# A change to a kernel

A Trainium2 kernel in raw Bass for eight cores. Each change is traced through the code before it is run; then its result is given, and at the end why.

## The inputs

From the reference program:

~~~python
kernel_name = 'mk_adaln_d2_jaxref_r8_92a024'
~~~

The reference program's inputs, by name, type and shape, before any split over the cores:

~~~text
L0_attn_x: float32 [2, 1024, 256]
L0_attn_W_DKV: float32 [256, 64]
L0_attn_b_DKV: float32 [64]
L0_attn_W_DQ: float32 [256, 64]
L0_attn_b_DQ: float32 [64]
L0_attn_W_UK: float32 [64, 256]
L0_attn_b_UK: float32 [256]
L0_attn_W_UV: float32 [64, 256]
L0_attn_b_UV: float32 [256]
L0_attn_W_UQ: float32 [64, 256]
L0_attn_b_UQ: float32 [256]
L0_attn_W_KR: float32 [256, 16]
L0_attn_b_KR: float32 [16]
L0_attn_W_QR: float32 [256, 16]
L0_attn_b_QR: float32 [16]
L0_attn_W_O: float32 [256, 256]
L0_attn_b_O: float32 [256]
L0_ffn_gate_w: float32 [32, 256]
L0_ffn_w_gate: float32 [32, 256, 96]
L0_ffn_w_up: float32 [32, 256, 96]
L0_ffn_w_down: float32 [32, 96, 256]
L0_c: float32 [2, 256]
L0_wmod: float32 [256, 1536]
L1_attn_wq: float32 [256, 256]
L1_attn_bq: float32 [256]
L1_attn_wk: float32 [256, 256]
L1_attn_bk: float32 [256]
L1_attn_wv: float32 [256, 256]
L1_attn_bv: float32 [256]
L1_attn_wo: float32 [256, 256]
L1_attn_bo: float32 [256]
L1_ffn_w_gate: float32 [256, 8]
L1_ffn_w_gate_up: float32 [8, 256, 256]
L1_ffn_w_down: float32 [8, 128, 256]
L1_ffn_w_sh_gate_up: float32 [256, 1024]
L1_ffn_w_sh_down: float32 [512, 256]
L1_c: float32 [2, 256]
L1_wmod: float32 [256, 1536]
~~~

## The kernel

This version passes the check below. Parts that the changes do not touch are left out, as marked.

~~~python
from contextlib import ExitStack
import numpy as np
import concourse.bass as bass
from concourse import mybir
F32 = mybir.dt.float32
I32 = mybir.dt.int32
F16 = mybir.dt.float16
BF16 = mybir.dt.bfloat16
ALU = mybir.AluOpType
ACT = mybir.ActivationFunctionType
AX = mybir.AxisListType
CORES = 8
P = 128
B, S, D = 2, 1024, 256
OWN = B * S // CORES
NT, NO = S // P, OWN // P
CH = 512
NC, CT = S // CH, CH // P
KT = D // P
H, DH = 16, 16
G, HG = 4, 4
LAT = 64
LK = LAT + DH + 1
QK = 2 * DH
# ... lines 25 to 28 left out
NSH = ISH // P
WT = 3 * D
VH = DH + 1
VW = H * VH + 16
KVW = D + 2 * (P + 1)
EPS = 1e-5
ROOT_BITS = 0x5F3759DF - (1 << 22) - (1 << 31)
SHIFT_A, SCALE_A, SHIFT_B, SCALE_B = range(4)
HALVES = 2 * G
STEPS = HALVES * NT
UNITS = CT * HG
MAXIMA = HALVES * UNITS
ROW_AT = 6
AFTER = {15: [("project", 1, 1), ("project", 2, 0)], 18: [("project", 2, 1)],
         31: [("project", 3, 0), ("project", 3, 1)]}
AHEAD = 3
BY_TABLE = 4
BKV_AT, WO_AT, ONES_AT = 7, 12, 9
FIRST, RATE = 7 * HG - 2, 11
PAIRS0, PAIRS1 = NF0 // 2, NF1 // 2 + 1
FREED = [(g + 1) * 2 * HG * S // (4 * WT) for g in range(G)]
def build(nc, a, out):
    with ExitStack() as ctx:
        def sb(name, shape, dt=F32):
            return ctx.enter_context(nc.sbuf_tensor(name, shape, dt))
        def sem(name):
            return ctx.enter_context(nc.semaphore(name))
        psum = ctx.enter_context(nc.psum_tensor("psum", [P, 8 * 512], F32))
        bank = [psum[:, i * 512:(i + 1) * 512] for i in range(8)]
        O_ST = 0
        O_SRCK = O_ST + 2 * G * HG * S * 2
        O_V = O_SRCK + G * 2 * S * 2
        O_CTX = O_V + NT * VW * 4
        O_UP = O_CTX + G * S * 4
        O_W1 = NF0 * 2 * WT * 2
        O_HT = max(O_UP + 2048, O_W1 + (NF1 + 2) * 2 * WT * 2)
        O_XH = O_HT + KT * S * 4
        O_ACT = O_XH + 2 * CT * D * 4
        ARENA = O_ACT + 3 * 2 * CH * 4
        arena = sb("arena", [P, ARENA // 4])
        def part(off, n, dt=F32):
            v = arena[:, off // 4:off // 4 + n * (4 if dt == F32 else 2) // 4]
            return v if dt == F32 else v.bitcast(dt)
# ... lines 72 to 84 left out
        RP = 3 * H
# ... lines 86 to 128 left out
        routing_d = nc.dram_tensor("routing_d", (NC, E0, CH), F32).ap()
# ... lines 130 to 135 left out
        m16 = sb("m16", [P, 2, UNITS], F16)
        mpart = sb("mpart", [P, 2, NC, UNITS], F16)
        prob, rest = sb("prob", [P, CT, E0 + 8]), sb("rest", [P, CT, E0 + 8])
        prob3 = sb("prob3", [P, CT, 3 * E0], BF16)
        sums = sb("sums", [P, NC, 64])
        sparts = sb("sparts", [P, NC, 3, 64], BF16)
        qT = wsel[:, 0:KT * OWN].rearrange("p (k t) -> p k t", k=KT)
        rT = wt_place[0:RP, S // 2:S].bitcast(BF16).rearrange("p (q t) -> p q t", q=2)
        up16 = [z.bitcast(F16).rearrange("p (h n) -> p h n", h=2) for z in (
            part(O_UP, G * P)[0:LK], wt_place[0:LK, S // 2:S // 2 + G * P],
            small[0:LK, c0 + S + 2 * G * P + D:c0 + S + 2 * G * P + 2 * D])]
# ... lines 147 to 165 left out
        def o_tok(n, k):
            return tmpa[:, n * D + k * P:n * D + (k + 1) * P]
        KV_BANK = (4, 5, 2, 3)
        def kv_psum(t0, n):
            b = KV_BANK[t0]
            return psum[:, b * 512:(b + n) * 512].rearrange("p (t n) -> p t n", t=n)
        def kv_tile(n):
            return (kv1 if n // CT else kv0)[:, n % CT]
        def key_pair(k):
            return kv0[:, 2 * k:2 * k + 2, 0:D], hT[:, k, CH:2 * CH].rearrange("p (t d) -> p t d", t=2)
        def key_and_query(g, i, k):
            a16 = arena[i * QK:(i + 1) * QK, :].bitcast(F16)
            key = O_SRCK // 2 + (2 * g + (0, 1, 0)[k]) * S
            apart = O_CTX // 2 + (2 * g + (1, 1, 0)[k]) * S - key
            return a16[:, key:key + 2 * apart].rearrange("p (o n) -> p o n", o=2)[:, :, 0:S]
        def ctx_cols(g, lo, n):
            off = (O_CTX + g * 4 * S) // 4 + lo
            return arena[:, off:off + n]
# ... lines 184 to 188 left out
        ld_mod = [sem(f"ld_mod{l}") for l in range(3)]
        ld_x = [sem(f"ld_x{c}") for c in range(NC)]
        zeros_ready, gps_ready, gate_raw = sem("zeros_ready"), sem("gps_ready"), sem("gate_raw")
        ones_ready = sem("ones_ready")
# ... lines 193 to 197 left out
        ln_var, ln_sd, xh_ready, tr_done, hT_ready, h32_ready, hhi_ready, hlo_ready = (
            sem("ln_var"), sem("ln_sd"), sem("xh_ready"), sem("tr_done"), sem("hT_ready"),
            sem("h32_ready"), sem("hhi_ready"), sem("hlo_ready"))
        latps_ready, lat_ready, lat_hi, lat_lo, up_split, up_ready, hi_done, lowps_ready, lo_done, vps_ready, v_done, pool_init = (
            sem("latps_ready"), sem("lat_ready"), sem("lat_hi"), sem("lat_lo"), sem("up_split"), sem("up_ready"),
            sem("hi_done"), sem("lowps_ready"), sem("lo_done"), sem("vps_ready"), sem("v_done"), sem("pool_init"))
        stack_ld = [sem(f"stack_ld{g}") for g in range(G)]
        max_ready, max_free, m_ready, mps_ready, mT_ready, mrow_ld = (
            sem("max_ready"), sem("max_free"), sem("m_ready"), sem("mps_ready"), sem("mT_ready"), sem("mrow_ld"))
        s_ready, exp_done, pv_done, pv_copied = sem("s_ready"), sem("exp_done"), sem("pv_done"), sem("pv_copied")
        ld_sums, rsum_ready, ld_rT, rb_ready, norm_done, wos_ready, op_ready, x_new = (
            [sem(f"ld_sums{c}") for c in range(NC)], sem("rsum_ready"), [sem(f"ld_rT{c}") for c in range(NC)],
            sem("rb_ready"), sem("norm_done"), sem("wos_ready"), sem("op_ready"), sem("x_new"))
        lg_ready, lgs_ready, e_ready, route_ready, wtr_done, wT_ready = (
# ... lines 212 to 224 left out
        def halves_before(n, c):
            return KT * (piece(n, c) - NC)
        PIECES = ((0, 0), (0, 1), (1, 0), (1, 1), (2, 0), (2, 1), (2, 2), (3, 0))
        def piece(n, c):
            return PIECES.index((n, c))
        def tiles(n, c):
            return CT if n < 2 or (n, c) == (2, 0) else NO
        def first_tile(n, c):
            return CT + NO * (c - 1) if n == 2 and c else CT * c
        def tiles_through(n, c):
            return sum(tiles(*at) for at in PIECES[:piece(n, c) + 1])
        def tr_bank(n, c, k):
            if n == 1:
                return 6 + k if c else 4 + k
            if n == 2:
                return 6 + k
            return 2 * c + k
        def tr_out(n, c, k):
            at = NO * P if (n, c) == (2, 2) else 0
            return bank[tr_bank(n, c, k)][:, at:at + tiles(n, c) * P]
        def score_slot(h, r, i):
            return h * 32 + r * HG + i + (h + 1) + (1 if r > ROW_AT and h < HALVES - 1 else 0)
        def row_slot(h):
            return 0 if h == 0 else (h - 1) * 32 + (ROW_AT + 1) * HG + h
# ... lines 249 to 252 left out
        BEFORE = slots.index(("maximum", UNITS))
        SLOTS_FIRST = slots.index(("maximum", 2 * UNITS)) - BEFORE
        def slots_after(n, i):
            def taken(m):
                first = min(m, FIRST)
                return min(BEFORE + first * SLOTS_FIRST // FIRST + (m - first) * RATE // (5 * HG), len(slots))
            of_step = range(taken(n * HG), taken((n + 1) * HG))
            return {0: of_step[0:1], 3: of_step[1:2], HG: of_step[2:]}.get(i, ())
        def in_step(n):
            return any(slots_after(n, i) for i in range(HG + 1))
        def unit(u):
            kh, rest_ = divmod(u, UNITS // NC)
            return kh, rest_ // 2, rest_ % 2
        SIDE_A, SIDE_B = psum[:, 0:1024], psum[:, 1024:2048]
        def pair(e):
            return psum[:, (4 + 2 * (e % 2)) * 512:(6 + 2 * (e % 2)) * 512]
        LOADS = 3 * HG * 16
# ... lines 270 to 274 left out
        def _(sp):
# ... lines 276 to 288 left out
            def load_stack(g, k):
                for i in range(HG):
                    sp.dma_start(stacks[k * QK:(k + 1) * QK, g, :, i, :],
                                 key_and_query(g, i, k)).then_inc(stack_ld[g], 16)
            def load_sums(c):
                sp.wait_ge(pv_copied, G * (c + 1))
                for g in range(G):
                    sp.dma_start(sums[32 * g:32 * (g + 1), c, :],
                                 ctx_cols(g, c * CH, CH)[DH:P:32, :]).then_inc(ld_sums[c], 16)
            def load_reciprocals(c):
                sp.wait_ge(rsum_ready, c + 1)
                for k in range(3):
                    sp.dma_start(rT[k * H:(k + 1) * H, c, :], sparts[:, c, k, :]).then_inc(ld_rT[c], 16)
# ... lines 302 to 317 left out
            def load_max_row(h):
                q, g = divmod(h, G)
                sp.wait_ge(mT_ready, h + 1)
                sp.dma_start(qst[96:97, g, :, q * CH:(q + 1) * CH], mT).then_inc(mrow_ld, 16)
# ... lines 322 to 329 left out
            def write_routing(c):
                sp.wait_ge(wT_ready, 2 + c)
                sp.dma_start(routing_d[c], wT[c]).then_inc(st_routing, 16)
                sp.wait_ge(st_routing, 16 * (c + 1))
            write_routing(0)
            for tau in range(BY_TABLE, NC * NF0):
                c, j = divmod(tau, NF0)
                if tau == BY_TABLE + AHEAD:
# ... lines 338 to 343 left out
                if tau == NF0 + WO_AT:
                    sp.wait_ge(moe[0]["down_done"], NF0 + W0_BELOW)
                    for dst, s_ in ((wo1[:, :, :], a["wo1"]), (bo1, a["bo1"])):
                        sp.dma_start(dst, s_).then_inc(ld_l1, 16)
                if tau >= BY_TABLE + AHEAD:
                    sp.wait_ge(moe[0]["wgu_done"], tau - AHEAD + 1)
# ... lines 350 to 359 left out
        def _(pool):
# ... lines 361 to 366 left out
            for k in range(3):
                v.tensor_copy(up16[k][:, 0, :], up32[k]).then_inc(up_split, 1)
                pool.wait_ge(up_split, 2 * k + 1)
                v.tensor_tensor(up16[k][:, 1, :], up32[k], up16[k][:, 0, :], ALU.subtract).then_inc(up_split, 1)
            pool.wait_ge(ld_ident, 16)
            v.tensor_scalar(minus16[:, :], ident[:, :], -1.0, None, ALU.mult)
# ... lines 373 to 381 left out
            pool.dma_start(kst[96:97, 0:2, :, :].rearrange("o g i t -> o g (i t)"),
                           a["minus"].bitcast(F16).unsqueeze(0)).then_inc(ld_minus[0], 16)
            pool.wait_ge(latps_ready, 2 * NC)
            pool.dma_start(selB, a["selB"]).then_inc(ld_selB, 16)
            pool.wait_ge(gate_raw, 2)
# ... lines 387 to 406 left out
            def load_pair(n):
                if n < 2:
                    pool.wait_ge(vps_ready, NT)
                    pool.wait_ge(lat_ready, 2 * NC)
                else:
                    pool.wait_ge(w_split, n - 1)
                src = a["w_moe0"][:, n, :] if n < PAIRS0 else a["w_moe1"][:, n - PAIRS0, :]
                pool.dma_start(stage[:, n % 2, :], src).then_inc(ld_stage[n % 2], 16)
# ... lines 415 to 448 left out
        def _(act):
# ... lines 450 to 452 left out
            def modulation(l, kind, k):
                return mod[:, l, 2 * kind + k:2 * kind + k + 1]
            def for_latents(c):
                for k in range(KT):
                    act.wait_ge(tr_done, KT * c + k + 1)
                    nc.scalar.activation(hT[:, k, c * CH:(c + 1) * CH], bank[tr_bank(0, c, k)], ACT.Identity,
                                         bias=modulation(0, SHIFT_A, k),
                                         scale=modulation(0, SCALE_A, k)).then_inc(hT_ready, 1)
            def high_halves(n, c, ks=range(KT)):
                l, kind = n // 2, (SCALE_A, SHIFT_A) if n % 2 == 0 else (SCALE_B, SHIFT_B)
                w, lo = tiles(n, c) * P, first_tile(n, c) * P
                for k in ks:
                    act.wait_ge(tr_done, KT * piece(n, c) + k + 1)
                    if k:
                        act.wait_ge(h32_ready, halves_before(n, c) + k)
                    nc.scalar.activation(hhi[:, k, lo:lo + w], tr_out(n, c, k), ACT.Identity,
                                         bias=modulation(l, kind[1], k),
                                         scale=modulation(l, kind[0], k)).then_inc(hhi_ready, 1)
            def norm_sd(n, c):
                t0 = first_tile(n, c)
                t1 = t0 + tiles(n, c)
                act.wait_ge(ln_var, piece(n, c) + 1)
                nc.scalar.activation(sd[:, t0:t1], mv[:, t0:t1, 1], ACT.Sqrt, bias=eps[:, :]).then_inc(ln_sd, 1)
            def lat_cast(c, s_):
                act.wait_ge(lat_ready, 2 * c + s_ + 1)
                nc.scalar.activation(lat16[:, c, s_, 0, :], lat[:, c, s_, :], ACT.Copy).then_inc(lat_hi, 1)
            norm_sd(0, 0)
            act.wait_ge(mod_ready, 1)
            for_latents(0)
            norm_sd(0, 1)
            lat_cast(0, 0)
            for_latents(1)
            lat_cast(0, 1)
            nc.scalar.activation(red[:, 0, 0:1], eps[:, :], ACT.Exp)
            lat_cast(1, 0)
            lat_cast(1, 1)
            def project_high(ps, g, c):
                for o, dst in enumerate((srcq, srck)):
                    act.wait_ge(up_ready, 2 * (2 * g + c) + o + 1)
                    nc.scalar.activation(dst[:, g, 0, c * CH:(c + 1) * CH], ps[:, o * CH:(o + 1) * CH],
                                         ACT.Copy).then_inc(hi_done, 1)
            def project_low(ps, g, c):
                for o, dst in enumerate((srcq, srck)):
                    act.wait_ge(lowps_ready, 2 * (2 * g + c) + o + 1)
                    nc.scalar.activation(dst[:, g, 1, c * CH:(c + 1) * CH], ps[:, o * CH:(o + 1) * CH],
                                         ACT.Copy).then_inc(lo_done, 1)
            def empty_slot(e):
                kind, *at = slots[e]
                if kind == "project":
                    project_high(pair(e), *at)
            def copy_values(ps, j):
                act.wait_ge(pool_init, 1)
                for t in range(CT):
                    act.wait_ge(vps_ready, CT * j + (2 if t < 2 else 4))
                    vt = vals[:, j * CT + t, 0:H * VH].rearrange("p (h e) -> p h e", h=H)
                    nc.scalar.activation(vt[:, :, 0:DH], ps[:, t * D:(t + 1) * D].rearrange("p (h e) -> p h e", h=H),
                                         ACT.Copy).then_inc(v_done, 1)
            def max_row(h):
                act.wait_ge(mps_ready, h + 1)
                if h:
                    act.wait_ge(mrow_ld, h * 16)
                else:
                    act.wait_ge(latps_ready, 2 * NC)
                nc.scalar.activation(mT, bank[row_slot(h) % 3][0:HG, 0:CH // 2].bitcast(F16),
                                     ACT.Copy).then_inc(mT_ready, 1)
                q, g = divmod(h, G)
                if h < 2:
                    act.wait_ge(mT_ready, h + 1)
                    act.dma_start(qst[96:97, g, :, q * CH:(q + 1) * CH], mT).then_inc(mrow_ld, 16)
            def copy_context(h):
                q, g = divmod(h, G)
                act.wait_ge(pv_done, (h + 1) * NT)
                act.wait_ge(stack_ld[g], LOADS)
                nc.scalar.activation(ctx_cols(g, q * CH, CH), bank[3], ACT.Copy).then_inc(pv_copied, 1)
            def router_exp(n, n_exp, nt):
                act.wait_ge(lgs_ready, n + 1)
                nc.scalar.activation(prob[:, 0:nt, 0:n_exp], prob[:, 0:nt, 0:n_exp], ACT.Exp).then_inc(e_ready, 1)
            def routing_rows(c):
                act.wait_ge(wtr_done, 2 + c)
                if c:
                    act.wait_ge(moe[0]["wb_ready"], BY_TABLE)
                nc.scalar.activation(wT[c], bank[7 if c else 6][0:E0, 0:CH], ACT.Copy).then_inc(wT_ready, 1)
            def router_out(n, n_exp, lo, nt):
                act.wait_ge(wtr_done, 1 if n == 0 else 4)
                if n == 2:
                    act.wait_ge(st_routing, NC * 16)
                nc.scalar.activation(w3T[0:3 * n_exp, lo:lo + nt * P],
                                     bank[7][0:3 * n_exp, 0:nt * P // 2].bitcast(BF16), ACT.Copy).then_inc(wT_ready, 1)
            project_high(SIDE_A, 0, 0)
            project_high(SIDE_B, 0, 1)
            project_low(SIDE_A, 0, 0)
            project_low(SIDE_B, 0, 1)
            copy_values(SIDE_A, 0)
            project_high(SIDE_B, 1, 0)
            copy_values(SIDE_A, 1)
            project_low(SIDE_B, 1, 0)
            act.wait_ge(modps_ready, 2)
            nc.scalar.activation(mod_rows, bank[2][0:3 * 32, :], ACT.Copy).then_inc(row_copied, 1)
            for l in range(2):
                act.wait_ge(gps_ready, l + 1)
                nc.scalar.activation(gate[:, l].rearrange("p a d -> p (a d)"), bank[(3, 1)[l]],
                                     ACT.Copy).then_inc(gate_raw, 1)
            max_row(0)
            for e in range(UNITS, BEFORE):
                empty_slot(e)
            act.wait_ge(lat_lo, 2 * NC)
            for n in range(STEPS):
                h, r = divmod(n, NT)
                if n >= 2:
                    act.wait_ge(pv_done, n - 1)
                for i in range(HG):
                    act.wait_ge(s_ready, n * HG + i + 1)
                    nc.scalar.activation(probs[:, r % 2, i, :], bank[score_slot(h, r, i) % 3], ACT.Exp,
                                         scale=DH ** -0.5).then_inc(exp_done, 1)
                    for e in slots_after(n, i):
                        empty_slot(e)
                    if n == TR0 + 1 and i == 0:
# ... lines 570 to 581 left out
            def key_exp(k):
                keys, place = key_pair(k)
                act.wait_ge(kv_done, 2 * (k + 1))
                nc.scalar.activation(place, keys, ACT.Exp).then_inc(ek_ready, 1)
            def query_features(k):
                act.wait_ge(qps_ready, 1)
                z = bank[7][:, k * OWN:(k + 1) * OWN]
                nc.scalar.activation(qT[:, k, :], z, ACT.Relu, bias=bq[:, k:k + 1])
                nc.scalar.activation(tmpc[:, k, :], z, ACT.Exp, bias=bq[:, k:k + 1]).then_inc(eq_ready, 1)
            def experts(l, nf, n_chunks, w):
                s = moe[l]
                def cast(tau):
                    act.wait_ge(s["wgu_done"], tau + 1)
                    if tau >= 4:
                        act.wait_ge(s["down_done"], tau - 3)
                    nc.scalar.activation(ahi[:, tau % 4, 0:w], wgu[:, tau % 2, 0:w],
                                         ACT.Copy).then_inc(s["hi_ready"], 1)
# ... lines 599 to 630 left out
                cast(n_chunks * nf - 1)
            experts(0, NF0, NC, CH)
            norm_sd(2, 1)
            high_halves(2, 1, (0,))
# ... lines 635 to 655 left out
        def _(pe):
            mm = nc.tensor.matmul
            def modulate(at, n):
                l, m = divmod(n, 8)
                for k in range(KT):
                    ins = mm(at, wmod[:, l, k, m * P:(m + 1) * P], sc[:, k, l:l + 1],
                             start=(k == 0), stop=(k == KT - 1))
                return ins
            def norm_tr(n, c):
                pe.wait_ge(xh_ready, tiles_through(n, c))
                for k in range(KT):
                    for t in range(tiles(n, c)):
                        m = first_tile(n, c) + t
                        ins = nc.tensor.transpose(tr_out(n, c, k)[:, t * P:(t + 1) * P],
                                                  xh[:, m // CT, m % CT, k * P:(k + 1) * P], ident[:, :])
                    ins.then_inc(tr_done, 1)
            def latent(c, s_):
                for k in range(KT):
                    ins = mm(bank[4 + 2 * c + s_][0:LK, :], wd[:, k, s_ * LK:(s_ + 1) * LK],
                             hT[:, k, c * CH:(c + 1) * CH], start=(k == 0), stop=(k == KT - 1))
                ins.then_inc(latps_ready, 1)
            PASSES = ((0, 0), (0, 1), (1, 0))
            def project_half(ps, g, c, s_):
                for o, (hs, hm) in enumerate(PASSES):
                    ins = mm(ps[:, s_ * CH:(s_ + 1) * CH], up16[s_][:, hs, g * P:(g + 1) * P],
                             lat16[:, c, s_, hm, :], start=(o == 0), stop=(o == 2))
                ins.then_inc(up_ready, 1)
            def project(ps, g, c):
                for s_ in range(2):
                    project_half(ps, g, c, s_)
            def project_less_high(ps, g, c):
                for s_, src in enumerate((srcq, srck)):
                    pe.wait_ge(hi_done, 2 * (2 * g + c) + s_ + 1)
                    mm(ps[:, s_ * CH:(s_ + 1) * CH], minus16[:, :], src[:, g, 0, c * CH:(c + 1) * CH], start=False,
                       stop=True, skip_group_check=True).then_inc(lowps_ready, 1)
            def project_values(ps, j, ts):
                for t in ts:
                    for o, (hs, hm) in enumerate(PASSES):
                        ins = mm(ps[:, t * D:(t + 1) * D], lat16[:, j, 1, hs, t * P:(t + 1) * P], up16[2][:, hm, :],
                                 start=(o == 0), stop=(o == 2))
                    ins.then_inc(vps_ready, 1)
            def modulate_rows(k):
                for n in range(3):
                    l, o = divmod(n + 1, 2)
                    ins = mm(bank[2][32 * n:32 * n + 32, :], scb[:, k, l, 0:32],
                             wmod[:, l, k, o * 2 * D:(o + 1) * 2 * D], start=(k == 0), stop=(k == KT - 1))
                if k == KT - 1:
                    ins.then_inc(modps_ready, 1)
            def modulate_gate(l, k):
                ins = mm(bank[(3, 1)[l]], scb[:, k, l, :], wmod[:, l, k, 4 * D:6 * D], start=(k == 0),
                         stop=(k == KT - 1))
                if k == KT - 1:
                    ins.then_inc(gps_ready, 1)
            def maximum(ps, m):
                h, u = divmod(m, UNITS)
                (q, g), (kh, t, j) = divmod(h, G), unit(u)
                if u % (UNITS // NC) == 0 and q == 0:
                    pe.wait_ge(hi_done, 4 * g + 2 * (kh + 1))
                for o in range(2):
                    rows = slice((2 * j + o) * QK, (2 * j + o + 1) * QK)
                    ins = mm(ps[:, o * CH:(o + 1) * CH], srcq[rows, g, 0, q * CH + t * P:q * CH + (t + 1) * P],
                             srck[rows, g, 0, kh * CH:(kh + 1) * CH], start=True, stop=True)
                ins.then_inc(max_ready, 1)
            def fill_slot(e):
                if e >= 2:
                    kind, *at = slots[e - 2]
                    if kind == "project":
                        pe.wait_ge(lo_done, 2 * (2 * at[0] + at[1] + 1))
                    else:
                        pe.wait_ge(max_free, at[0] + 1)
                kind, *at = slots[e]
                if kind == "project":
                    project(pair(e), *at)
                else:
                    maximum(pair(e), *at)
            def keep_clock(operand, b, n):
                for _ in range(n):
                    mm(bank[b], operand[:, 0:P], operand[:, 0:CH], start=True, stop=True)
            pe.wait_ge(zeros_ready, 1)
            keep_clock(hhi[:, 0, :], 7, 26)
            pe.wait_ge(sc_ready, 1)
            pe.wait_ge(ld_mod[0], 16)
            for m in range(4):
                ins = modulate(bank[6][:, m:m + 1], m)
            ins.then_inc(modps_ready, 1)
            pe.wait_ge(ld_ident, 16)
            norm_tr(0, 0)
            keep_clock(hhi[:, 0, :], 7, 6)
            pe.wait_ge(ld_wd, 16)
            pe.wait_ge(hT_ready, KT)
            latent(0, 0)
            norm_tr(0, 1)
            latent(0, 1)
            pe.wait_ge(hT_ready, KT * NC)
            for s_ in range(2):
                latent(1, s_)
            def free_slot(slot):
                if slot < 3:
                    return
                old = slot - 3
                rows = [h for h in range(HALVES) if row_slot(h) <= old]
                if row_slot(rows[-1]) == old:
                    pe.wait_ge(mT_ready, len(rows))
                else:
                    pe.wait_ge(exp_done, old + 1 - len(rows))
            def max_transposes(h):
                slot = row_slot(h)
                free_slot(slot)
                pe.wait_ge(m_ready, h + 1)
                for t in range(CT):
                    ins = nc.tensor.transpose(bank[slot % 3][0:HG, t * P // 2:(t + 1) * P // 2].bitcast(F16),
                                              m16[:, h % 2, t * HG:(t + 1) * HG], id16[:, :])
                ins.then_inc(mps_ready, 1)
            def score(h, r, i):
                q, g = divmod(h, G)
                slot = score_slot(h, r, i)
                free_slot(slot)
                if r == 0 and i == 0:
                    if q == 0:
                        pe.wait_ge(stack_ld[g], LOADS)
                    pe.wait_ge(mrow_ld, 16 * (h + 1))
                mm(bank[slot % 3], kst[0:97, g, i, r * P:(r + 1) * P], qst[0:97, g, i, q * CH:(q + 1) * CH],
                   start=True, stop=True).then_inc(s_ready, 1)
# ... lines 779 to 781 left out
                pe.wait_ge(exp_done, HG * (n + 1))
                if n == 0:
                    pe.wait_ge(v_done, NT)
                if r == 0 and h:
                    pe.wait_ge(pv_copied, h)
                for i in range(HG):
                    c = (g * HG + i) * VH
                    ins = mm(bank[3][32 * i:32 * i + 32, :], vals[:, r, c:c + 32], probs[:, r % 2, i, :],
                             start=(r == 0), stop=(r == NT - 1))
                ins.then_inc(pv_done, 1)
            def spread(c, g, b):
                mm(bank[b], selB[:, g * P:(g + 1) * P], rT[:, c, :], start=True, stop=True).then_inc(rb_ready, 1)
            def out_proj(n, b):
                for g in range(G):
                    ins = mm(bank[b][:, 0:D], ctx_cols(g, n * P, P), wos[:, g, :], start=(g == 0), stop=(g == G - 1))
                ins.then_inc(op_ready, 1)
            def logits(n, c, gw, n_exp, b, part=0, parts=1):
                pe.wait_ge(h32_ready, halves_before(n, c) + KT)
                per = tiles(n, c) // parts
                for t in range(part * per, (part + 1) * per):
                    m = first_tile(n, c) + t
                    for k in range(KT):
                        ins = mm(bank[b][:, t * n_exp:(t + 1) * n_exp], hT[:, k, m * P:(m + 1) * P], gw[:, k, :],
                                 start=(k == 0), stop=(k == KT - 1))
                if part == parts - 1:
                    ins.then_inc(lg_ready, 1)
            pe.wait_ge(up_split, 6)
            pe.wait_ge(lat_lo, 2)
            project(SIDE_A, 0, 0)
            pe.wait_ge(lat_lo, 2 * NC - 1)
            project_half(SIDE_B, 0, 1, 0)
            pe.wait_ge(lat_lo, 2 * NC)
            project_half(SIDE_B, 0, 1, 1)
            for m in range(UNITS):
                fill_slot(m)
                if m == 1:
                    pe.wait_ge(const_ready, 1)
                    project_less_high(SIDE_A, 0, 0)
                    project_less_high(SIDE_B, 0, 1)
                if m == 2:
                    pe.wait_ge(lo_done, 2)
                    project_values(SIDE_A, 0, (0, 1))
                if m == 3:
                    project_values(SIDE_A, 0, (2, 3))
                if m in (4, 5):
                    pe.wait_ge(lo_done, 4)
                    project_half(SIDE_B, 1, 0, m - 4)
                if m == 6:
                    pe.wait_ge(v_done, CT)
                    project_values(SIDE_A, 1, (0, 1))
                if m == 7:
                    project_values(SIDE_A, 1, (2, 3))
                if m == 8:
                    project_less_high(SIDE_B, 1, 0)
                if m in (9, 10):
                    if m == 9:
                        pe.wait_ge(lo_done, 6)
                        pe.wait_ge(scb_ready, 1)
                        pe.wait_ge(ld_mod[1], 16)
                        pe.wait_ge(ld_mod[2], 16)
                    modulate_rows(m - 9)
                if m == 11:
                    keep_clock(up16[0][:, 0, :], 3, 2)
                if m in (12, 13):
                    modulate_gate(0, m - 12)
                if m in (14, 15):
                    pe.wait_ge(v_done, NT)
                    modulate_gate(1, m - 14)
            max_transposes(0)
            for e in range(UNITS, BEFORE):
                fill_slot(e)
            pe.wait_ge(gate_raw, 2)
            keep_clock(up16[0][:, 0, :], 3, 3)
            def router(n, n_exp, nt):
                pe.wait_ge(route_ready, n + 1)
                for t in range(nt):
                    ins = nc.tensor.transpose(bank[7][0:3 * n_exp, t * P // 2:(t + 1) * P // 2].bitcast(BF16),
                                              prob3[:, t, 0:3 * n_exp], idb16[:, :])
                ins.then_inc(wtr_done, 1)
            def router_rows(c):
                pe.wait_ge(route_ready, c + 1)
                for t in range(CT):
                    ins = nc.tensor.transpose(bank[7 if c else 6][0:E0, t * P:(t + 1) * P], prob[:, t, 0:E0],
                                              ident[:, :])
                ins.then_inc(wtr_done, 1)
            for n in range(STEPS):
                h, r = divmod(n, NT)
                if n == 0:
                    pe.wait_ge(ld_minus[0], 16)
                if n == 2 * NT:
                    pe.wait_ge(ld_minus[1], 16)
                for i in range(HG):
                    score(h, r, i)
                    if n == 0:
                        keep_clock(up16[0][:, 0, :], 3, 2)
                    for e in slots_after(n, i):
                        fill_slot(e)
# ... lines 879 to 907 left out
            def biases(b):
                mm(bank[b], ident[:, :], bkv[:, :], start=True, stop=False)
            def keys_values(n, b):
                for o, (k, wh, h) in enumerate(terms1):
                    ins = mm(bank[b], h[:, k, n * P:(n + 1) * P], W1[:, NF1 + k, wh, 0:2 * D],
                             start=(n < CT and o == 0), stop=(o == len(terms1) - 1))
                ins.then_inc(kvps_ready, 1)
            def queries(b):
                for m in range(KT):
                    for o, (k, wh, h) in enumerate(terms1):
                        ins = mm(bank[b][:, m * OWN:(m + 1) * OWN],
                                 W1[:, NF1 + k, wh, 2 * D + m * P:2 * D + (m + 1) * P],
                                 h[:, k, 0:OWN], start=(o == 0), stop=(o == len(terms1) - 1))
                ins.then_inc(qps_ready, 1)
            def keys_values_sum(n0, n1):
                for n in range(n0, n1):
                    for hh in range(2):
                        o = D + hh * (P + 1)
                        ins = mm(bank[hh][:, 0:P + 1], kv_tile(n)[:, hh * P:(hh + 1) * P], kv_tile(n)[:, o:o + P + 1],
                                 start=(n == 0), stop=(n == NT - 1))
                        if n == NT - 1:
                            ins.then_inc(kvb_ps, 1)
            def experts(l, W, nf, n_chunks, w):
# ... lines 931 to 997 left out
                def next_layer(j):
# ... lines 999 to 1001 left out
                    if 0 <= n < CT:
                        if n == 0:
                            pe.wait_ge(hlo_ready, KT * (NC + 1))
                            pe.wait_ge(w_split, PAIRS0 + PAIRS1)
                        if n >= 2:
# ... lines 1007 to 1039 left out
            pe.wait_ge(exp_done, STEPS * HG)
            experts(0, W0, NF0, NC, CH)
            pe.wait_ge(ld_bkv, 16)
            pe.wait_ge(moe[0]["a_ready"], NC * NF0)
            for t in range(CT):
                biases(KV_BANK[t])
            pe.wait_ge(q_ready, KT)
            norm_tr(2, 1)
            pe.wait_ge(moe[0]["y_read"], NC * CT // 2)
            pe.wait_ge(k_ready, 2)
            keys_values_sum(0, CT)
# ... lines 1051 to 1057 left out
            for done, (n0, n1) in enumerate(((CT, CT + 2), (CT + 2, CT + 3), (CT + 3, CT + 4))):
                pe.wait_ge(k_ready, 2 + done + 1)
                keys_values_sum(n0, n1)
                if done == 0:
                    keep_clock(W1[:, 0, 0, :], 6, 3)
            for hh in range(2):
                pe.wait_ge(kvb_ready, hh + 1)
# ... lines 1065 to 1075 left out
            for n in range(NO):
# ... lines 1077 to 1080 left out
                ins.then_inc(op_ready, 1)
            keep_clock(W1[:, 0, 0, :], 2, 12)
            norm_tr(3, 0)
            pe.wait_ge(x_new, 2 * NT + NO)
# ... lines 1085 to 1087 left out
        def _(dve):
            v = nc.vector
            own = [0]
            def step(ins):
                own[0] += 1
                ins.then_inc(dve_self, 1)
                dve.wait_ge(dve_self, own[0])
            v.memset(hhi[:, 0, :], 0.0).then_inc(zeros_ready, 1)
            step(v.memset(eps[:, :], EPS))
            def stats(n, c):
                t0 = first_tile(n, c)
                t1 = t0 + tiles(n, c)
                for t in range(t0, t1):
                    ins = v.bn_stats(st6[:, t, :], x[:, t, :])
                step(ins)
                for t in range(t0, t1):
                    ins = v.bn_aggr(mv[:, t, :], st6[:, t, :])
                ins.then_inc(ln_var, 1)
                if (n, c) == (1, 0):
                    dve.wait_ge(ln_var, piece(n, c) + 1)
            def inverse_root(cols):
                half, y, t = sd[:, cols], rs[:, cols], st6[:, cols, 0]
                step(v.tensor_scalar(half, mv[:, cols, 1], EPS, 0.5, ALU.add, ALU.mult))
                step(v.tensor_scalar(y.bitcast(I32), half.bitcast(I32), -0.5, float(ROOT_BITS), ALU.mult, ALU.add))
                for _ in range(3):
                    step(v.tensor_tensor(t, y, y, ALU.mult))
                    step(v.tensor_tensor(t, t, half, ALU.mult))
                    step(v.scalar_tensor_tensor(y, t, 1.5, y, ALU.subtract, ALU.mult))
            def xhat(n, c):
                t0 = first_tile(n, c)
                cols = slice(t0, t0 + tiles(n, c))
                if (n, c) == (1, 0):
                    inverse_root(cols)
                else:
                    dve.wait_ge(ln_sd, piece(n, c) + 1 - (1 if n else 0))
                    step(v.reciprocal(rs[:, cols], sd[:, cols]))
                for m in range(t0, t0 + tiles(n, c)):
                    v.tensor_scalar(xh[:, m // CT, m % CT, :], x[:, m, :], mv[:, m, 0:1], rs[:, m:m + 1], ALU.subtract,
                                    ALU.mult).then_inc(xh_ready, 1)
            def one_more(n0, n1):
                cols = mod[:, :, :].rearrange("p l m -> p (l m)")[:, 4 * n0:4 * n1]
                scale = cols.rearrange("p (n s k) -> p n s k", s=2, k=KT)[:, :, 1, :]
                v.tensor_scalar(scale, scale, 1.0, None, ALU.add).then_inc(mod_ready, 1)
            def latent(c, s_):
                dve.wait_ge(latps_ready, 2 * c + s_ + 1)
                v.scalar_tensor_tensor(lat[:, c, s_, :], bank[4 + 2 * c + s_][0:LK, :], b81[0:LK, s_:s_ + 1],
                                       pe81[:, c * CH:(c + 1) * CH], ALU.add, ALU.mult).then_inc(lat_ready, 1)
            def latent_low(c, s_):
                dve.wait_ge(lat_hi, 2 * c + s_ + 1)
                v.tensor_tensor(lat16[:, c, s_, 1, :], lat[:, c, s_, :], lat16[:, c, s_, 0, :],
                                ALU.subtract).then_inc(lat_lo, 1)
            def empty_slot(e):
                kind, *at = slots[e]
                ps = pair(e)
                if kind == "project":
                    g, c = at
                    cols = slice(c * CH, (c + 1) * CH)
                    for o, dst in enumerate((srcq, srck)):
                        dve.wait_ge(hi_done, 2 * (2 * g + c) + o + 1)
                        v.tensor_tensor(dst[:, g, 1, cols], ps[:, o * CH:(o + 1) * CH], dst[:, g, 0, cols],
                                        ALU.subtract).then_inc(lo_done, 1)
                elif kind == "maximum":
                    h, u = divmod(at[0], UNITS)
                    kh, t, j = unit(u)
                    dve.wait_ge(max_ready, at[0] + 1)
                    if u == 0 and h >= 2:
                        dve.wait_ge(mps_ready, h - 1)
                    v.tensor_reduce(mpart[:, h % 2, kh, t * HG + 2 * j:t * HG + 2 * j + 2],
                                    ps.rearrange("p (o s) -> p o s", o=2), AX.X, ALU.max).then_inc(max_free, 1)
                    if u == UNITS - 1:
                        dve.wait_ge(max_free, UNITS * (h + 1))
                        v.tensor_tensor(m16[:, h % 2, :], mpart[:, h % 2, 0, :], mpart[:, h % 2, 1, :],
                                        ALU.max).then_inc(m_ready, 1)
            def reciprocal_part(c, o):
                r, pt = sums[:, c, :], sparts[:, c]
                k, rest_of_k = divmod(o - 1, 2)
                if o == 0:
                    dve.wait_ge(ld_sums[c], 16 * G)
                    step(v.reciprocal(r, r))
                elif rest_of_k:
                    step(v.tensor_tensor(r, r, pt[:, k, :], ALU.subtract))
                elif k < 2:
                    step(v.tensor_copy(pt[:, k, :], r))
                else:
                    v.tensor_copy(pt[:, k, :], r).then_inc(rsum_ready, 1)
            dve.wait_ge(ld_x[0], 16)
            stats(0, 0)
            xhat(0, 0)
            dve.wait_ge(modps_ready, 1)
            step(v.tensor_copy(mod[:, 0, 0:4], bank[6][:, 0:4]))
            one_more(0, 1)
            dve.wait_ge(ld_x[1], 16)
            stats(0, 1)
            xhat(0, 1)
            dve.wait_ge(ld_pe, 2 * 16)
            for s_ in range(2):
                latent(0, s_)
                latent_low(0, s_)
            for s_ in range(2):
                latent(1, s_)
            for s_ in range(2):
                latent_low(1, s_)
            for e in range(len(slots)):
                empty_slot(e)
                if slots[e][0] == "maximum" and RECIP_AT <= slots[e][1] < RECIP_AT + 6:
                    reciprocal_part(0, slots[e][1] - RECIP_AT)
                if slots[e] == ("maximum", UNITS - 1):
                    dve.wait_ge(ld_modcols, 3 * 16)
                    one_more(1, 4)
            def normalise(c, g, b):
                dve.wait_ge(rb_ready, c * G + g + 1)
                z = ctx_cols(g, c * CH, CH)
                v.tensor_tensor(z, bank[b], z, ALU.mult).then_inc(norm_done, 1)
            def residual(n, b):
                dve.wait_ge(op_ready, n + 1)
                v.tensor_tensor(x[:, n, :], bank[b][:, 0:D], x[:, n, :], ALU.add).then_inc(x_new, 1)
            def modulated(n, c):
                l, kind = n // 2, (SCALE_A, SHIFT_A) if n % 2 == 0 else (SCALE_B, SHIFT_B)
                w, lo = tiles(n, c) * P, first_tile(n, c) * P
                for o, k in enumerate((1, 0)):
                    dve.wait_ge(tr_done, KT * piece(n, c) + k + 1)
                    if o:
                        dve.wait_ge(hhi_ready, halves_before(n, c) + o)
                    scale, shift = (mod[:, l, 2 * i + k:2 * i + k + 1] for i in kind)
                    v.tensor_scalar(hT[:, k, lo:lo + w], tr_out(n, c, k), scale, shift, ALU.mult,
                                    ALU.add).then_inc(h32_ready, 1)
            def low_halves(n, c):
                lo = first_tile(n, c) * P
                cols = slice(lo, lo + tiles(n, c) * P)
                dve.wait_ge(h32_ready, halves_before(n, c) + KT)
                for k in range(KT):
                    dve.wait_ge(hhi_ready, halves_before(n, c) + k + 1)
                    v.tensor_tensor(hlo[:, k, cols], hT[:, k, cols], hhi[:, k, cols],
                                    ALU.subtract).then_inc(hlo_ready, 1)
            def over(row, n_exp, nt):
                return red[:, row, 0:nt].unsqueeze(2).to_broadcast([P, nt, n_exp])
            def router_logits(n, n_exp, nt, b):
                lg = bank[b][:, 0:nt * n_exp].rearrange("p (t e) -> p t e", t=nt)
                dve.wait_ge(lg_ready, n + 1)
                step(v.tensor_reduce(red[:, 0, 0:nt], lg, AX.X, ALU.max))
                v.tensor_tensor(prob[:, 0:nt, 0:n_exp], lg, over(0, n_exp, nt), ALU.subtract).then_inc(lgs_ready, 1)
            def router_largest(n, n_exp, top_k, nt):
                pr, rst = prob[:, 0:nt, 0:n_exp], rest[:, 0:nt, 0:n_exp]
                dve.wait_ge(e_ready, n + 1)
                if n < NC:
                    step(v.tensor_reduce(red[:, 1, 0:nt], pr, AX.X, ALU.add))
                    step(v.tensor_scalar(red[:, 1, 0:nt], red[:, 1, 0:nt], 1e-9, None, ALU.mult))
# ... lines 1235 to 1247 left out
            def router_weights(n, n_exp, nt):
                pr = prob[:, 0:nt, 0:n_exp]
                step(v.tensor_reduce(red[:, 0, 0:nt], pr, AX.X, ALU.add))
                if n < NC:
                    step(v.tensor_tensor(red[:, 0, 0:nt], red[:, 0, 0:nt], red[:, 1, 0:nt], ALU.max))
                step(v.reciprocal(red[:, 1, 0:nt], red[:, 0, 0:nt]))
# ... lines 1254 to 1268 left out
            def keys_values(n, b):
                dve.wait_ge(ld_bkv, 16)
                dve.wait_ge(kvps_ready, n + 1)
                v.tensor_tensor(kv_tile(n)[:, 0:D], bank[b][:, 0:D], bkv[:, 0:D], ALU.add)
                dst = kv_tile(n)[:, D:KVW].rearrange("p (h e) -> p h e", h=2)[:, :, 0:P]
                v.tensor_tensor(dst, bank[b][:, D:2 * D].rearrange("p (h e) -> p h e", h=2),
                                bkv[:, D:2 * D].rearrange("p (h e) -> p h e", h=2), ALU.add).then_inc(kv_done, 1)
            def key_features(k):
                keys, place = key_pair(k)
                dve.wait_ge(ek_ready, k + 1)
                step(v.tensor_scalar(place, place, 1.0, None, ALU.min))
                v.scalar_tensor_tensor(keys, keys, 0.0, place, ALU.max, ALU.add).then_inc(k_ready, 1)
            def query_features(k):
                dve.wait_ge(eq_ready, k + 1)
                v.scalar_tensor_tensor(qT[:, k, :], tmpc[:, k, :], 1.0, qT[:, k, :], ALU.min,
                                       ALU.add).then_inc(q_ready, 1)
# ... lines 1285 to 1287 left out
                def low(tau):
                    dve.wait_ge(s["hi_ready"], tau + 1)
                    v.tensor_tensor(alo[:, tau % 4, 0:w], wgu[:, tau % 2, 0:w], ahi[:, tau % 4, 0:w],
                                    ALU.subtract).then_inc(s["a_ready"], 1)
# ... lines 1292 to 1294 left out
                    def gated(k):
                        g2 = gate[:, l, 1, :].unsqueeze(1).to_broadcast([P, 2, D])
                        v.tensor_tensor(through[:, k, :].rearrange("p (t d) -> p t d", t=2),
                                        bank[k].rearrange("p (t d) -> p t d", t=2), g2,
                                        ALU.mult).then_inc(s["y_read"], 1)
                    def added(k):
                        xc = x[:, c * ct + 2 * k:c * ct + 2 * k + 2, :]
                        v.tensor_tensor(xc, through[:, k, :].rearrange("p (t d) -> p t d", t=2), xc,
                                        ALU.add).then_inc(x_new, 2)
# ... lines 1304 to 1321 left out
                def gate_first_chunk():
                    dve.wait_ge(s["down_done"], nf)
                    for k in range(ct // 2):
                        g2 = gate[:, 0, 1, :].unsqueeze(1).to_broadcast([P, 2, D])
                        v.tensor_tensor(gated0[:, k, :].rearrange("p (t d) -> p t d", t=2),
                                        bank[k].rearrange("p (t d) -> p t d", t=2), g2,
                                        ALU.mult).then_inc(s["y_read"], 1)
                def add_first_chunk(k):
                    dve.wait_ge(s["y_read"], ct // 2)
                    xc = x[:, 2 * k:2 * k + 2, :]
                    v.tensor_tensor(xc, gated0[:, k, :].rearrange("p (t d) -> p t d", t=2), xc,
                                    ALU.add).then_inc(x_new, 2)
# ... lines 1334 to 1429 left out
            router_weights(0, E0, CT)
            experts(0, NF0, NC, CH)
            modulated(2, 1)
            low_halves(2, 1)
# ... lines 1434 to 1476 left out
def constants():
    h_of = np.arange(P) // DH
    head = np.tile(np.arange(H), 3)
# ... lines 1480 to 1496 left out
def rotary():
    rope = np.arange(S, dtype=np.float32)[:, None] * np.exp(
        np.arange(0, DH, 2, dtype=np.float32) * np.float32(-np.log(10000.0) / DH))
    pe81 = np.ones((LK, S), np.float32)
    pe81[LAT:LAT + DH:2] = np.sin(rope).T
    pe81[LAT + 1:LAT + DH:2] = np.cos(rope).T
    return pe81
def ktiles(w):
    return w.reshape(-1, P, w.shape[1]).transpose(1, 0, 2)
# ... lines 1506 to 1518 left out
    def up(w, b):
        u = np.zeros((LK, H, QK), np.float32)
        u[0:LAT, :, 0:DH] = w.reshape(LAT, H, DH)
        u[LAT:LAT + DH, :, DH:] = np.eye(DH, dtype=np.float32)[:, None, :]
        u[LK - 1, :, 0:DH] = b.reshape(H, DH)
        return u.reshape(LK, H * QK)
# ... lines 1525 to 1532 left out
    def moe(g, u, dn):
        n = g.shape[1] // P
        w = np.empty((P, n, WT), np.float32)
        w[:, :, 0:D] = g.reshape(KT, P, n, P).transpose(1, 2, 0, 3).reshape(P, n, D)
        w[:, :, D:2 * D] = u.reshape(KT, P, n, P).transpose(1, 2, 0, 3).reshape(P, n, D)
        w[:, :, 2 * D:] = dn.reshape(n, P, D).transpose(1, 0, 2)
        return w.reshape(P, n // 2, 2 * WT)
# ... lines 1540 to 1553 left out
def layout_core(f, core):
    b, own = divmod(core, CORES // B)
    d = {
        "x": np.roll(f["L0_attn_x"][b], -own * OWN, 0),
        "pe81": np.roll(rotary(), -own * OWN, 1),
        "cT": ktiles(np.stack([f["L0_c"][b], f["L1_c"][b]], 1)).reshape(P, KT * 2),
    }
    return {k: np.ascontiguousarray(v) for k, v in d.items()}
def kernel(**inputs):
# ... lines 1563 to 1568 left out
    aps = {k: nc.dram_tensor(f"in_{k}", v.shape, F32, kind="ExternalInput").ap() for k, v in cores[0].items()}
    out = nc.dram_tensor("out", (OWN, D), F32, kind="ExternalOutput").ap()
# ... lines 1571 to 1575 left out
~~~

## The check

Each version is built for the chip and then run in the instruction-level simulator with its race detector on. The run must end, and the outputs must be finite and agree with the reference within bounds. A version can fail by a data race, a semaphore race, a deadlock, NaN or inf, wrong values, a read of memory that it has not written, or a refusal by the build. The simulator fills memory that was never written with NaN and refuses most reads of bytes that still belong to an earlier tile. The race detector takes semaphore waits and drains, with what follows from them, as order. Queue order serves between TensorE's matmuls and transposes, except in the row-tile case below; on another engine it does not order a compute instruction's write after an earlier compute instruction's read, whatever the distance. It also counts as data races, when nothing orders them, two engines on one PSUM bank and 32-partition quadrant, reads included; two matmuls from different row tiles of one tiling mode into one bank and quadrant; and two Pool instructions in which different Q7 cores both read or both write the same 16 partitions, the cores being counted from each operand's start partition. A wait on an engine's compute instruction covers its earlier compute instructions. Most reads of SBUF or PSUM bytes last written under another tensor's name are refused, padding included.

## Change 1, to the kernel above

~~~diff
--- before.py
+++ after.py
@@ -485,7 +485,6 @@
             lat_cast(0, 1)
             nc.scalar.activation(red[:, 0, 0:1], eps[:, :], ACT.Exp)
             lat_cast(1, 0)
-            lat_cast(1, 1)
             def project_high(ps, g, c):
                 for o, dst in enumerate((srcq, srck)):
                     act.wait_ge(up_ready, 2 * (2 * g + c) + o + 1)
@@ -539,8 +538,9 @@
                 nc.scalar.activation(w3T[0:3 * n_exp, lo:lo + nt * P],
                                      bank[7][0:3 * n_exp, 0:nt * P // 2].bitcast(BF16), ACT.Copy).then_inc(wT_ready, 1)
             project_high(SIDE_A, 0, 0)
+            lat_cast(1, 1)
+            project_low(SIDE_A, 0, 0)
             project_high(SIDE_B, 0, 1)
-            project_low(SIDE_A, 0, 0)
             project_low(SIDE_B, 0, 1)
             copy_values(SIDE_A, 0)
             project_high(SIDE_B, 1, 0)
@@ -747,8 +747,11 @@
             norm_tr(0, 1)
             latent(0, 1)
             pe.wait_ge(hT_ready, KT * NC)
-            for s_ in range(2):
-                latent(1, s_)
+            latent(1, 0)
+            pe.wait_ge(up_split, 6)
+            pe.wait_ge(lat_lo, 2)
+            project(SIDE_A, 0, 0)
+            latent(1, 1)
             def free_slot(slot):
                 if slot < 3:
                     return
@@ -805,43 +808,42 @@
                                  start=(k == 0), stop=(k == KT - 1))
                 if part == parts - 1:
                     ins.then_inc(lg_ready, 1)
-            pe.wait_ge(up_split, 6)
-            pe.wait_ge(lat_lo, 2)
-            project(SIDE_A, 0, 0)
-            pe.wait_ge(lat_lo, 2 * NC - 1)
-            project_half(SIDE_B, 0, 1, 0)
-            pe.wait_ge(lat_lo, 2 * NC)
-            project_half(SIDE_B, 0, 1, 1)
             for m in range(UNITS):
+                if m == 1:
+                    pe.wait_ge(lat_ready, 2 * NC)
                 fill_slot(m)
-                if m == 1:
+                if m == 0:
+                    pe.wait_ge(lat_lo, 2 * NC - 1)
+                    project_half(SIDE_B, 0, 1, 0)
                     pe.wait_ge(const_ready, 1)
                     project_less_high(SIDE_A, 0, 0)
+                if m == 1:
+                    pe.wait_ge(lat_lo, 2 * NC)
+                    project_half(SIDE_B, 0, 1, 1)
+                if m == 2:
                     project_less_high(SIDE_B, 0, 1)
-                if m == 2:
+                if m == 3:
                     pe.wait_ge(lo_done, 2)
                     project_values(SIDE_A, 0, (0, 1))
-                if m == 3:
+                if m == 4:
                     project_values(SIDE_A, 0, (2, 3))
-                if m in (4, 5):
+                if m in (5, 6):
                     pe.wait_ge(lo_done, 4)
-                    project_half(SIDE_B, 1, 0, m - 4)
-                if m == 6:
+                    project_half(SIDE_B, 1, 0, m - 5)
+                if m == 7:
                     pe.wait_ge(v_done, CT)
                     project_values(SIDE_A, 1, (0, 1))
-                if m == 7:
+                if m == 8:
                     project_values(SIDE_A, 1, (2, 3))
-                if m == 8:
+                if m == 9:
                     project_less_high(SIDE_B, 1, 0)
-                if m in (9, 10):
-                    if m == 9:
+                if m in (10, 11):
+                    if m == 10:
                         pe.wait_ge(lo_done, 6)
                         pe.wait_ge(scb_ready, 1)
                         pe.wait_ge(ld_mod[1], 16)
                         pe.wait_ge(ld_mod[2], 16)
-                    modulate_rows(m - 9)
-                if m == 11:
-                    keep_clock(up16[0][:, 0, :], 3, 2)
+                    modulate_rows(m - 10)
                 if m in (12, 13):
                     modulate_gate(0, m - 12)
                 if m in (14, 15):
@@ -1183,12 +1185,13 @@
             for s_ in range(2):
                 latent(0, s_)
                 latent_low(0, s_)
-            for s_ in range(2):
-                latent(1, s_)
-            for s_ in range(2):
-                latent_low(1, s_)
+            latent(1, 0)
+            latent_low(1, 0)
+            latent(1, 1)
             for e in range(len(slots)):
                 empty_slot(e)
+                if e == 0:
+                    latent_low(1, 1)
                 if slots[e][0] == "maximum" and RECIP_AT <= slots[e][1] < RECIP_AT + 6:
                     reciprocal_part(0, slots[e][1] - RECIP_AT)
                 if slots[e] == ("maximum", UNITS - 1):
~~~

### Trace

1. The hunks in order.
 - ACT: `lat_cast(1, 1)` leaves its place before the projections (reads `lat`, writes `lat16`, `lat_hi`).
 - ACT: it returns after `project_high(SIDE_A, 0, 0)`, and `project_low(SIDE_A, 0, 0)` goes before `project_high(SIDE_B, 0, 1)` (banks 0-3, `hi_done`, `lo_done`).
 - PE: `latent(1, 0)`, then the waits on `up_split` 6 and `lat_lo` 2, `project(SIDE_A, 0, 0)`, `latent(1, 1)` (banks 6, 0/1, 7).
 - PE unit loop: the second halves of (0,1) move behind slots 0 and 1; values, (1,0) and `modulate_rows` shift by one; `keep_clock` at m == 11 goes; a `lat_ready` wait comes before slot 1.
 - DVE: `latent_low(1, 0)` moves ahead of `latent(1, 1)`; `latent_low(1, 1)` follows `empty_slot(0)`.

2. Start of the chain. Does PE stall on `lat_lo` 2 before `latent(1, 1)`? DVE's `latent_low(0, 1)` needs `lat_hi` 2, from ACT's `lat_cast(0, 1)`, which follows `for_latents(1)`. That needs `tr_done` 4, from `norm_tr(0, 1)`, already issued by PE. `up_split` 6 comes from Pool. Its printed wait on `latps_ready` 4 comes after the splits. Lines 361 to 366 of Pool and the SP loads are left out, so nothing further is claimed about them.

3. The middle of the chain, by values. PE: `latps_ready` 3, `up_ready` 1 and 2, `latps_ready` 4.
 - DVE: `latent(1, 0)` at `latps_ready` 3 gives `lat_ready` 3.
 - ACT: `lat_cast(1, 0)` gives `lat_hi` 3, then DVE gives `lat_lo` 3.
 - ACT: `project_high(SIDE_A, 0, 0)` needs `up_ready` 1 and 2 and gives `hi_done` 2.
 - DVE: `latent(1, 1)` gives `lat_ready` 4; ACT's `lat_cast(1, 1)` gives `lat_hi` 4.
 ACT has no wait on anything PE issues after its current point, so this stretch closes.

4. Slot 0. `maximum(pair(0), 0)` waits `hi_done` 0+2(0+1) = 2, then writes banks 4 and 5. Are DVE's reads of those banks by `latent(0, 0)` and `latent(0, 1)` over? `lat_lo` 2 is a later DVE instruction, and a wait covers the earlier ones. DVE then runs `empty_slot(0)` at `max_ready` 1, gives `max_free` 1, and only then waits `lat_hi` 4. PE meanwhile waits `lat_lo` 3, already supplied in step 3. No cycle.

5. Slot 1 takes banks 6 and 7, last written by `latent(1, 0)` and `latent(1, 1)`, and read by DVE. `fill_slot(1)` has e < 2, so it waits on no slot. The added `pe.wait_ge(lat_ready, 2 * NC)` is met only when both DVE reads have finished. Without it the bank pair would be open; with it the pair is ordered. Bank 6 was earlier read by DVE for `mod`; `mod_ready` leads to `hT_ready`, which PE awaited.

6. The (0,1) projection. At m = 0 half 0 gives `up_ready` 3 into bank 2; at m = 1 `lat_lo` 4 is awaited and half 1 gives `up_ready` 4 into bank 3. ACT waits 2(0+1)+o+1 = 3, 4. `lat_lo` 4 needs DVE past slot 0 and `lat_hi` 4, both available. Banks 2 and 3 were last read by `for_latents(1)`, covered by `hT_ready` 4.

7. Does ACT's new order deadlock? `project_low(SIDE_A, 0, 0)` waits `lowps_ready` 1 and 2, issued at m = 0 after `hi_done` 1 and 2. Then `project_high(SIDE_B, 0, 1)` gives `hi_done` 3 and 4, and PE's `project_less_high(SIDE_B, 0, 1)` at m = 2 awaits exactly those and gives `lowps_ready` 3 and 4. PE reaches m = 2 on `max_free` 1 and needs nothing from `project_high(SIDE_B, 0, 1)` before. The counters stay monotonic in the index formula.

8. Accumulation bits. `project_less_high` uses `start=False` onto banks 0/1 and 2/3. Does an intervening start clear them? Between them PE writes banks 7, 4, 5, 6 and 2 or 3 for their own group, and before SIDE_B's adds also banks 0 and 1. The Trainium skill's PSUM page limits a start to the output's own bank, so the partial sums remain and are added to. ACT's reads of a bank precede PE's add through `hi_done`.

9. Middle trips.
 - m = 3: `lo_done` 2 frees banks 0 and 1; values give `vps_ready` 2, at m = 4 they give 4. ACT's `copy_values(SIDE_A, 0)` reads bank 0 at 2 and bank 1 at 4.
 - m = 5, 6: `lo_done` 4, halves of (1,0) with m - 5 = 0, 1; `up_ready` 5, 6, as ACT expects.
 - m = 7, 8: `v_done` 4, values to `vps_ready` 8.
 - m = 8: `maximum` awaits `hi_done` 4, given.
 - m = 9: `hi_done` 5 and 6, `lowps_ready` 6.
 ACT's order high(1,0), values 1, low(1,0) meets these in turn.

10. Last trips. At m = 10 `lo_done` 6 frees banks 2 and 3; `modulate_rows(0)` and `(1)` run at 10 and 11 with `modps_ready` 2. Gates use bank 3 at 12, 13 and bank 1 at 14, 15 after `v_done` 8. The removed `keep_clock` wrote only bank 3, which nobody read. DVE awaits `ld_modcols` after slot 15, fed by `modps_ready` 2 from m = 11, so PE is not held. `max_transposes(0)` uses bank 0, freed by `v_done` 8.

11. Row tiles. Could `maximum` (K = 32) meet a full-height matmul on the same bank without order? Bank 4/5 and 6/7 predecessors are separated by DVE reads PE waits on. Later slots go through `max_free`, or through `lo_done` where the slot two before is a projection.

12. SBUF orders lost. `project_high(SIDE_A, 0, 0)` may now write `srcq`, `srck` while `latent(1, 1)` reads `hT` and `wd` on PE, and `pe81` and bank 7 on DVE. Are those bytes shared? `key_and_query` puts `srck` at `O_SRCK` and `srcq` at `O_CTX`; `hT` is at `O_HT`, above both. The column arithmetic of `small` around `up16[2]` suggests a preceding block of S columns, apart from the arena. `wd`'s and `lat`'s placements are in left-out lines; no printed line shows an overlap.

13. `latent_low(1, 1)` reads `lat` and `lat16[:, 1, 1, 0]` after slot 0's reduce, which writes `mpart`, a separate tensor. PE reads `lat16` of (1,1) only after `lat_lo` 4; values with j = 1 at m = 7 come later still. Part (1,0) is read after `lat_lo` 3. Each is written first.

14. Weighing. No printed wait is unreachable, no counter is met by the wrong increment, and each bank handoff has a wait. The riskiest new access is slot 1's write of banks 6 and 7 after `latent(1, 1)`; `pe.wait_ge(lat_ready, 2 * NC)` closes it. What remains is an unseen alias of `wd` or `lat` with the source buffers. The forecast is a pass.

Verdict before the run: it passes the check (chance of passing: 86 in 100).

### Result

The version passed the check. It also gave the right result on a Trainium2 chip.

## Why change 1 passed

A near version failed with a data race:

~~~text
PsumBankConflict: PSUM bank conflict (core 0): DVE READ(psum) and the earlier PE WRITE(psum) both use PSUM bank 7, partitions 0-31, and nothing orders them: the earlier instruction is PE instruction #79 and engine DVE is only synchronized with PE instructions through #70.
Prior Instruction I-1937 :  PE Matmult out=[dt.float32@psum_set+3584:[[4096, 128], [1, 512]]] in=[dt.float16@arena_set+7012352:[[72704, 32], [1, 512]], dt.float16@arena_set+7026176:[[72704, 32], [1, 128]]] start_tensor_calc=True stop_tensor_calc=True tile_size=(32, 128) tile_position=(96, 0)  update:S[max_ready]++1
[cut]
~~~

From that version to this one:

~~~diff
--- before.py
+++ after.py
@@ -810,4 +810,6 @@
                     ins.then_inc(lg_ready, 1)
             for m in range(UNITS):
+                if m == 1:
+                    pe.wait_ge(lat_ready, 2 * NC)
                 fill_slot(m)
                 if m == 0:
~~~

The place most easily broken is slot 1. `pair(1)` is banks 6 and 7, and `latent(1, 1)` now fills bank 7 late, just before the unit loop. In the old kernel PE waited for `lat_lo` 4 before any slot, and that count lies behind every latent read by DVE. In the new order PE enters slot 1 with only `lat_lo` 3 awaited, and `latent_low(1, 0)` runs on DVE before `latent(1, 1)`. So that count does not cover DVE's read of bank 7. `fill_slot(1)` adds no slot wait because of `if e >= 2`, and `maximum` waits on `hi_done` only where `u % (UNITS // NC) == 0`, so not in slot 1. The `hi_done` 2 that PE awaited at slot 0 comes from ACT and does not follow that DVE read.

The added lines `if m == 1:` and `pe.wait_ge(lat_ready, 2 * NC)` supply the missing order: `lat_ready` 4 is the increment on DVE's own read.

The near version differs only by those two lines. Its message names a DVE read and a PE matmul on bank 7 (offset 3584, 7 x 512) that updates `max_ready`, 32 rows at `tile_position=(96, 0)`. That is `maximum`'s second output of slot 1, with DVE synchronized only through PE #70. The excerpt gives no DVE instruction id, but the read is that of `latent(1, 1)`. From the last matmul of PE's `latent(1, 1)`, PE issues two matmuls for slot 0, three for `project_half`, two for `project_less_high` and two for slot 1, nine in all, which is the distance from #70 to #79. Slot 1's own reduce waits for `max_ready` 2, so it cannot be the unordered read. The deciding rule, one bank and quadrant for one engine at a time unless ordered, is stated by the check, the message and the skill's PSUM page.

The trace in hindsight. The forecast was right, and step 5 decided it: it says of `lat_ready` that without it "the bank pair would be open", which the near version's run shows for bank 7. Bank 6 was already covered through `lat_lo` 3, which follows DVE's `latent(1, 0)`; the wait matters for bank 7 alone.

Step 10 is false in "The removed `keep_clock` wrote only bank 3, which nobody read": ACT's `project_low(SIDE_B, 1, 0)` reads bank 3 as the second half of SIDE_B, and `gate[:, 0]` is copied from it later. The removal is harmless because the call's output was never used. Step 1 is loose in "the second halves of (0,1)": both halves of that projection move, half 0 behind slot 0 and half 1 behind slot 1, as step 6 has it.

Step 12 rested on left-out placements of `wd` and `lat`, step 2 on unseen Pool and SP lines. The simulator pass settles both for the checker, and the chip result was right.

To carry over. When a reordering replaces one late wait by an earlier count, check for each PSUM bank's next writer that some wait still covers the last read by another engine, above all in slots exempt from the usual slot wait.
